# A change to a kernel

A Trainium2 kernel in raw Bass. Each change is traced through the code before it is run; then its result is given, and at the end why.

## The inputs

From the reference program:

~~~python
kernel_name = 'mk_flamingo_gated_d1_seqx_r4_e1a205'
~~~

The reference program's inputs, by name, type and shape:

~~~text
x: float32 [128, 128, 256]
ctx_1024: float32 [128, 128, 256]
g_xattn: float32 [1]
g_ffn: float32 [1]
L0_xattn_wq: float32 [256, 256]
L0_xattn_wk: float32 [256, 256]
L0_xattn_wv: float32 [256, 256]
L0_xattn_wo_w: float32 [256, 256]
L0_xattn_wo_b: float32 [256]
L0_ffn_w_router: float32 [256, 16]
L0_ffn_w_fc: float32 [16, 256, 128]
L0_ffn_w_gate: float32 [16, 256, 128]
L0_ffn_w_proj: float32 [16, 128, 256]
~~~

## The kernel

This version passes the check below. Parts that the changes do not touch are left out, as marked.

~~~python
from contextlib import ExitStack
import numpy as np
import concourse.bass as bass
from concourse import mybir
# ... lines 5 to 10 stand in the diff
P = 128
SEQS, SEQ, DIM = 128, 128, 256
HEADS = 16
DK = DIM // HEADS
WINDOW = 64
KC = DIM // P
PAIRS = SEQS // 2
UNITS = 8
EXPERTS, TOPK, HID = 16, 2, 128
CAP = TOPK * SEQ // EXPERTS
SLOTS = EXPERTS * CAP
GROUP = P // CAP
GROUPS = SEQS // GROUP
# ... lines 24 to 30 stand in the diff
    eng.wait_ge(sem, value)
class Pair:
    def __init__(self, i, c):
        self.i, self.c = i, c
    def __add__(self, d):
        return Pair(self.i, self.c + d)
    def __sub__(self, d):
        return Pair(self.i, self.c - d)
# ... lines 39 to 53 left out
    def landed(self):
        return (self.half + 1) * 16
def attention_block(nc, ctx, T, D):
    def sb(name, shape, dt=F32):
        return ctx.enter_context(nc.sbuf_tensor(name, shape, dt))
    def pb(name):
        return ctx.enter_context(nc.psum_tensor(name, [P, 512], F32))
    def sem(name):
        return ctx.enter_context(nc.semaphore(name))
    x_in_sb = sb("x_in_sb", [P, 2, 2, DIM])
# ... lines 64 to 75 left out
    ident = sb("ident_sb", [P, P])
# ... lines 77 to 115 left out
    logits = T["logits"]
# ... lines 117 to 128 left out
    M = {n: sem(n) for n in names}
    x_in = [sem("x_in0"), sem("x_in1")]
    c_in = [sem("c_in0"), sem("c_in1")]
    xr_in = [sem("xr_in0"), sem("xr_in1")]
    x1_out = [sem("x1_out0"), sem("x1_out1")]
    xn2_out = [sem("xn2_out0"), sem("xn2_out1")]
    def run(eng, step):
        for c in range(-3, 2):
            step(Pair(0, c))
        with eng.Fori(1, PAIRS // 2 - 2) as i:
            step(Pair(i, 0))
            step(Pair(i, 1))
        for c in range(PAIRS - 4, PAIRS + 2):
            step(Pair(0, c))
    block = ctx.enter_context(nc.Block())
    @block.sync
    def _(sp):
        for k, name in enumerate(("wq", "wk", "wv", "wo")):
            sp.dma_start(stage[:, k], D[name].rearrange("(k p) e -> p k e", p=P)).then_inc(M["wproj_in"], 16)
        for dst, name in ((cos, "cos"), (sin, "sin"), (band, "band"), (kmask, "kmask"), (ident, "ident")):
            sp.dma_start(dst[:], D[name]).then_inc(M["consts_in"], 16)
        sp.dma_start(wr[:, :, 0:EXPERTS], D["w_router"].rearrange("(k p) e -> p k e", p=P)).then_inc(M["consts_in"], 16)
        sp.dma_start(tb[:], D["wo_b"].partition_broadcast(P)).then_inc(M["consts_in"], 16)
        sp.dma_start(gates[:, 0:1], D["g_xattn"].partition_broadcast(P)).then_inc(M["consts_in"], 16)
        sp.dma_start(gates[:, 1:2], D["g_ffn"].partition_broadcast(P)).then_inc(M["consts_in"], 16)
        half = EXPERTS * 2 * HID
        flat = T["w_in"][:]
# ... lines 156 to 160 left out
        def step(s):
            n = s + 3
            if n.real:
                wait_for(sp, M["xn_done"], (n - 1).n)
                sp.dma_start(x_in_sb[:, n.par], D["x"][bass.ds(n.n * 2, 2)].rearrange("b t c -> t b c")) \
                    .then_inc(x_in[n.par], 16)
            n = s + 2
            if n.real:
                wait_for(sp, M["tc_done"], (n - 1).n)
                sp.dma_start(c_in_sb[:, n.par], D["ctx"][bass.ds(n.n * 2, 2)].rearrange("b t c -> t b c")) \
                    .then_inc(c_in[n.par], 16)
            n = s
            if n.real:
                wait_for(sp, M["xb_done"], (n - 1).n)
                sp.dma_start(xr_sb[:, n.par], D["x"][bass.ds(n.n * 2, 2)].rearrange("b t c -> t b c")) \
                    .then_inc(xr_in[n.par], 16)
            if s.beyond == -4:
                sp.dma_start(T["rev"][:], D["rev"]).then_inc(T["tables_in"], 16)
                sp.dma_start(T["before_f"][:], D["before"]).then_inc(T["tables_in"], 16)
            if isinstance(s.i, int) and 0 <= s.c - (PAIRS - 4) < len(expert_weights):
                dst, src = expert_weights[s.c - (PAIRS - 4)]
                sp.dma_start(dst, src).then_inc(T["w_landed"], 16)
            n = s - 2
            if n.real:
                sp.wait_ge(M["x1_done"], (n + 1).n)
                sp.dma_start(D["x1_d"][:, bass.ds(n.n * 2, 2)], x1[:, n.par]).then_inc(x1_out[n.par], 16)
                sp.wait_ge(M["xn2_done"], (n + 1).n)
                sp.dma_start(D["xn2_d"][:, bass.ds(n.n * 2, 2)], xn2[:, n.par]).then_inc(xn2_out[n.par], 16)
        run(sp, step)
        for q in x1_out + xn2_out:
            sp.wait_ge(q, 16 * (PAIRS // 2))
    @block.gpsimd
    def _(pool):
# ... lines 194 to 197 left out
        def residual(n):
            pool.wait_ge(xr_in[n.par], n.landed())
# ... lines 200 to 215 left out
        def rotate(n, a):
            qc, qs, rot = {"q": (q_cos, q_sin, q_rot), "k": (k_cos, k_sin, k_rot)}[a]
            pool.wait_ge(M[a + "_scaled"], (n + 1).n)
            for done in (a + "_hi_done", a + "_lo_done"):
                wait_for(pool, M[done], n.n)
            pool.tensor_tensor(rot[:, 0], qc[:, 0], qs[:, 1], ALU.subtract)
            pool.tensor_tensor(rot[:, 1], qc[:, 1], qs[:, 0], ALU.add).then_inc(M[a + "_rotated"], 1)
# ... lines 223 to 234 left out
        def step(s):
            if (s - 1).real:
                residual(s - 1)
            if (s + 2).real:
                scale_of_norm(s + 2)
            if (s + 1).real:
                rotate(s + 1, "q")
            if (s + 2).real:
                normed(s + 2)
            if (s + 1).real:
                rotate(s + 1, "k")
            if (s + 1).real:
                query_rest(s + 1)
            if (s - 1).real:
                scale_of_norm2(s - 1)
        run(pool, step)
    @block.scalar
    def _(act):
# ... lines 253 to 271 left out
        def copy_out_t(n, b):
            act.wait_ge(M["pv_done"], n.n * UNITS + 4 * b + 4)
            wait_for(act, M["o2_done"], n.n * 2 + b - 1)
            act.activation(out_t[:, b].rearrange("p i q -> p (i q)"), PO[:], ACT.Copy).then_inc(M["ot_copied"], 1)
        def input_head(n, a):
# ... lines 277 to 279 left out
            act.activation(hi[:].rearrange("p k b t -> p (k b t)"), F[:], ACT.Copy).then_inc(M[t + "_hi_done"], 1)
        def copy_normed2_t(n):
            act.wait_ge(M["x2t_done"], (n + 1).n)
            wait_for(act, M["rt_done"], n.n)
            act.activation(x2t[:].rearrange("p k b t -> p (k b t)"), F2[:], ACT.Copy).then_inc(M["x2t_copied"], 1)
        def copy_logits_t(n):
            act.wait_ge(M["rt_done"], (n + 1).n)
            wait_for(act, M["lg_done"], n.n)
            act.activation(lt_sb[:], F2[0:64, 0:SEQ], ACT.Copy).then_inc(M["lt_copied"], 1)
        def copy_values(n):
# ... lines 290 to 292 left out
            act.activation(v_aug[:, n.par, :, :, 0:DK].rearrange("p b h d -> p (b h) d"),
                           F0[:].rearrange("p (h d) -> p h d", d=DK), ACT.Copy).then_inc(M["v_ready"], 1)
        def attention_head(n):
            act.wait_ge(M["at_done"], (n + 1).n)
            wait_for(act, M["wo_done"], n.n)
            act.activation(at_hi[:].rearrange("p k b t -> p (k b t)"), F1[:], ACT.Copy).then_inc(M["at_hi_done"], 1)
        def query_head(n):
            wait_for(act, M["scores_done"], (n - 1).n * UNITS)
            act.wait_ge(M["q_rotated"], (n + 1).n)
            act.activation(q_hi[:, n.par].rearrange("p k b t -> p (k b t)"),
                           q_rot[:].rearrange("p k t -> p (k t)"), ACT.Copy).then_inc(M["q_hi_done"], 1)
# ... lines 304 to 311 left out
        def step(s):
            for k in range(UNITS):
                n, u = (s, k - 1) if k else (s - 1, UNITS - 1)
                if n.real:
                    exp_unit(n, u)
                if k == 0 and (s + 1).real:
                    input_head(s + 1, "x")
                if k == 5 and (s + 1).real:
                    copy_values(s + 1)
                if k == 5 and (s - 1).real:
                    attention_head(s - 1)
                n, u = (s, k - 2) if k >= 2 else (s - 1, k + UNITS - 2)
                if n.real:
                    copy_unit(n, u)
                if k == 1 and (s + 1).real:
                    input_head(s + 1, "c")
                if k == 1 and (s - 2).real:
                    copy_normed2_t(s - 2)
                if k == 2 and (s - 1).real:
                    copy_out_t(s - 1, 1)
                if k == 2 and (s - 2).real:
                    copy_logits_t(s - 2)
                if k == 4 and (s + 1).real:
                    query_head(s + 1)
                if k == 5 and (s + 1).real:
                    key_head(s + 1)
                if k == 6 and s.real:
                    copy_out_t(s, 0)
                if s.beyond == 0 and k == 5:
                    early = T["scaled"][:, 0:EARLY].rearrange("p b e -> p (b e)")
                    act.wait_ge(M["soft_step"], 2)
                    act.activation(early, early, ACT.Exp).then_inc(M["soft_exp"], 1)
        run(act, step)
    @block.vector
    def _(dve):
        dve.memset(wr[:, :, EXPERTS:32], 0.0).then_inc(M["setup_dve"], 1)
        dve.wait_ge(M["gate_tanh"], 1)
        dve.tensor_scalar(tb[:], tb[:], gates[:, 2:3], None, ALU.mult).then_inc(M["tb_done"], 1)
        dve.wait_ge(M["w_split"], 1)
        dve.tensor_tensor(w_lo[:].rearrange("p a k e -> p (a k e)"), stage[:].rearrange("p a k e -> p (a k e)"),
                          w_hi[:].rearrange("p a k e -> p (a k e)").bitcast(F32), ALU.subtract).then_inc(M["w_split"], 1)
# ... lines 353 to 386 left out
        def norm_stats(n):
            dve.wait_ge(x_in[n.par], n.landed())
# ... lines 389 to 414 left out
        def residual(n):
            dve.wait_ge(M["wo_done"], (n + 1).n)
            dve.wait_ge(M["xb_done"], (n + 1).n)
            wait_for(dve, x1_out[n.par], (n - 2).landed())
            dve.scalar_tensor_tensor(out=x1[:, n.par].rearrange("p b c -> p (b c)"), in0=F0[:],
                                     scalar=gates[:, 2:3], in1=xb[:].rearrange("p b c -> p (b c)"),
                                     op0=ALU.mult, op1=ALU.add).then_inc(M["x1_done"], 1)
# ... lines 422 to 434 left out
        def normed2(n):
            dve.wait_ge(M["rstd2_done"], (n + 1).n)
            wait_for(dve, xn2_out[n.par], (n - 2).landed())
# ... lines 438 to 446 left out
        def early_softmax(part):
# ... lines 448 to 450 left out
            if part == 0:
                dve.wait_ge(M["logits_done"], EARLY // 2)
                dve.tensor_reduce(row[:, 0], early_logits, AX_X, ALU.max).then_inc(M["soft_step"], 1)
            if part == 1:
                dve.wait_ge(M["soft_step"], 1)
                dve.tensor_tensor(early, early_logits, per_seq(row[:, 0]), ALU.subtract).then_inc(M["soft_step"], 1)
            if part == 2:
                dve.wait_ge(M["soft_exp"], 1)
                dve.tensor_reduce(row[:, 1], early, AX_X, ALU.add).then_inc(M["soft_step"], 1)
                dve.wait_ge(M["soft_step"], 3)
                dve.reciprocal(row[:, 2], row[:, 1]).then_inc(M["soft_step"], 1)
            if part == 3:
                dve.wait_ge(M["soft_step"], 4)
                dve.tensor_tensor(early, early, per_seq(row[:, 2]), ALU.mult).then_inc(M["soft_step"], 1)
        def step(s):
# ... lines 466 to 504 left out
    def _(pe):
# ... lines 506 to 508 left out
        def split_matmul(out, lhs, rhs, first=True, last=True):
            (lh, ll), (rh, rl) = lhs, rhs
            pe.matmul(out, lh, rh, start=first, stop=False)
            pe.matmul(out, ll, rh, start=False, stop=False)
            return pe.matmul(out, lh, rl, start=False, stop=last)
        def scores(n, u):
            b, i = divmod(u, 4)
            U = n.n * UNITS + u
            if u == 0:
                for done in ("q_hi_done", "q_lo_done", "k_hi_done", "k_lo_done"):
                    pe.wait_ge(M[done], (n + 1).n)
            wait_for(pe, M["rowmax_done"], U - 1)
            rows = slice(32 * i, 32 * i + 32)
# ... lines 522 to 533 left out
        def values_unit(n, u):
# ... lines 535 to 541 left out
            for j in range(4):
                head = 8 * (j // 2) + 2 * i + j % 2
# ... lines 544 to 576 left out
        def context_t(n):
            pe.wait_ge(c_in[n.par], n.landed())
# ... lines 579 to 592 left out
        def logits_t(n):
            pe.wait_ge(M["lt_copied"], (n + 1).n)
            pe.sem_inc(M["pe_passed"], 1)
            pe.transpose(F2[:, 256:320], lt_sb[:], ident[0:64, 0:64]).then_inc(M["lg_done"], 1)
        def input_projection(n, a):
            F, w, hi, lo, t, done = {"q": (F0, 0, xt_hi, xt_lo, "xt", "qt_done"),
# ... lines 599 to 601 left out
            project(F, w, hi, lo).then_inc(M[done], 1)
# ... lines 603 to 609 left out
        def value_projection(n):
            for done in ("ct_hi_done", "ct_lo_done", "q_scaled"):
                pe.wait_ge(M[done], (n + 1).n)
# ... lines 613 to 628 left out
        def step(s):
# ... lines 630 to 660 left out
                if k == 7 and s.real:
                    first_untransposed(s)
        run(pe, step)
def routing_block(nc, ctx, T, D):
    def sb(name, shape, dt=F32):
        return ctx.enter_context(nc.sbuf_tensor(name, shape, dt))
    def sem(name):
        return ctx.enter_context(nc.semaphore(name))
# ... lines 669 to 690 stand in the diff
    heads_done, rests_pool = sem("heads_done"), sem("rests_pool")
    step_done, exp_done, tables_done, ranks_done = sem("step_done"), sem("exp_done"), sem("tables_done"), sem("ranks_done")
    block = ctx.enter_context(nc.Block())
    def per_seq(a):
        return a.rearrange("p (b o) -> p b o", o=1).broadcast_to([P, SEQS, EXPERTS])
    @block.sync
# ... lines 697 to 702 stand in the diff
        late = scaled[:, EARLY:SEQS].rearrange("p b e -> p (b e)")
        act.activation(late, late, ACT.Exp) \
            .then_inc(exp_done, 1)
        act.wait_ge(T["w_landed"], 16 * (2 * KC + 1))
        for c in range(CH):
            act.activation(w_hi[:, c], w_in[:, c], ACT.Copy).then_inc(heads_done, 1)
    @block.gpsimd
    def _(pool):
        for c in range(CH):
# ... lines 712 to 718 stand in the diff
        pe.wait_ge(step_done, 10)
        for c in range(BANKS):
            one = chosen[:, 0, c * NB:(c + 1) * NB].rearrange("p b e -> p (b e)")
            pe.matmul(ranks[c][:, 0:NB * EXPERTS], before[:], one, start=True, stop=True)
            last = pe.matmul(ranks[BANKS + c][:, 0:NB * EXPERTS], ones[:], one, start=True, stop=False)
        last.then_inc(ranks_done, 1)
        pe.wait_ge(step_done, 16)
        for c in range(BANKS):
# ... lines 727 to 730 left out
    def _(dve):
        count = [0]
        def then(instruction):
            count[0] += 1
            instruction.then_inc(step_done, 1)
            dve.wait_ge(step_done, count[0])
# ... lines 737 to 751 left out
        for k in range(TOPK):
# ... lines 753 to 756 left out
            then(dve.tensor_tensor(chosen[:, k], all_rev, per_seq(rev_e[:, k]), ALU.is_equal))
            if k == 0:
                then(dve.scalar_tensor_tensor(out=scaled[:].rearrange("p b e -> p (b e)"),
                                              in0=chosen[:, 0].rearrange("p b e -> p (b e)"), scalar=-4.0,
                                              in1=scaled[:].rearrange("p b e -> p (b e)"),
                                              op0=ALU.mult, op1=ALU.add))
        then(dve.tensor_scalar(weight[:], prob[:], gates[:, 3:4], 0.5, ALU.mult, ALU.mult))
# ... lines 764 to 1019 stand in the diff
        def split_matmul(out, lhs, rhs, first=True, last=True):
            (lh, ll), (rh, rl) = lhs, rhs
            pe.matmul(out, lh, rh, start=first, stop=False)
# ... lines 1023 to 1083 stand in the diff
        def sb(name, shape, dt=F32):
# ... lines 1085 to 1091 stand in the diff
        T["scaled"] = sb("scaled", [P, SEQS, EXPERTS])
        T["row"] = sb("row", [P, 3, SEQS])
        T["rev"], T["before_f"] = sb("rev_sb", [P, EXPERTS]), sb("before_f", [P, P])
        T["tables_in"] = outer.enter_context(nc.semaphore("tables_in"))
        T["w_landed"] = outer.enter_context(nc.semaphore("w_landed"))
        T["iota"], T["ident2"] = sb("iota_sb", [P, SLOTS]), sb("ident2", [P, P])
        with ExitStack() as ctx:
            T["w_in"] = ctx.enter_context(nc.sbuf_tensor("w_in", [P, size], F32))
# ... lines 1100 to 1107 stand in the diff
            expert_block(nc, ctx, T, D)
def kernel(**inputs):
    import concourse.bacc as bacc
    from concourse.bass_utils import run_bass_kernel_spmd
    a = {k: np.ascontiguousarray(v) for k, v in inputs.items()}
    wo = np.ascontiguousarray(
        a["L0_xattn_wo_w"].T.reshape(KC, 4, 2, DK, DIM).transpose(1, 0, 2, 3, 4).reshape(DIM, DIM))
    inv_freq = (1.0 / 10000.0 ** (np.arange(P, dtype=np.float32) / np.float32(P))).astype(np.float32)
    angle = inv_freq[:, None] * np.arange(SEQ, dtype=np.float32)[None, :]
    at = np.arange(P)
    arrays = {
        "x": a["x"], "ctx": a["ctx_1024"], "g_xattn": a["g_xattn"], "g_ffn": a["g_ffn"],
        "wq": np.ascontiguousarray(a["L0_xattn_wq"].T), "wk": np.ascontiguousarray(a["L0_xattn_wk"].T),
        "wv": np.ascontiguousarray(a["L0_xattn_wv"].T), "wo": wo, "wo_b": a["L0_xattn_wo_b"],
        "w_router": a["L0_ffn_w_router"], "w_fc": a["L0_ffn_w_fc"], "w_gate": a["L0_ffn_w_gate"],
        "w_proj": a["L0_ffn_w_proj"],
        "cos": np.cos(angle).astype(np.float32), "sin": np.sin(angle).astype(np.float32),
        "band": np.where(np.abs(at[:, None] - at[None, :]) <= WINDOW, 0.0, FAR).astype(np.float32),
        "kmask": np.stack([np.where(at // DK % 2 == e, -float(DK) ** 0.5, 0.0) for e in range(2)], 1).astype(np.float32),
# ... lines 1127 to 1133 stand in the diff
    D["out"] = nc.dram_tensor("out", [SEQS, SEQ, DIM], F32, kind="ExternalOutput").ap()
    flamingo_kernel(nc, D)
    r = run_bass_kernel_spmd(nc, [arrays], core_ids=[0])
    return r.results[0]["out"]
~~~

## The check

Each version is built for the chip and then run in the instruction-level simulator with its race detector on. The run must end, and the outputs must be finite and agree with the reference within bounds. A version can fail by a data race, a semaphore race, a deadlock, NaN or inf, wrong values, a read of memory that it has not written, or a refusal by the build. The simulator fills memory that was never written with NaN and refuses most reads of bytes that still belong to an earlier tile.

## Change 1, to the kernel above

~~~diff
--- before.py
+++ after.py
@@ -5,6 +5,7 @@
 F32 = mybir.dt.float32
 F32R = mybir.dt.float32r
 BF16 = mybir.dt.bfloat16
+I32 = mybir.dt.int32
 ALU = mybir.AluOpType
 ACT = mybir.ActivationFunctionType
 AX_X = mybir.AxisListType.X
@@ -24,7 +25,6 @@
 EPS = 1e-5
 FAR = float(2.0 ** 100)
 EARLY = SEQS - 4
-GONE = 1000.0
 def wait_for(eng, sem, value):
     if isinstance(value, int) and value <= 0:
         return
@@ -669,22 +669,22 @@
     NB = 32
     BANKS = SEQS // NB
     scaled, row = T["scaled"], T["row"]
-    equal = sb("equal", [P, SEQS, EXPERTS])
+    equal = sb("equal", [P, TOPK, SEQS, EXPERTS])
     chosen = sb("chosen", [P, TOPK, SEQS, EXPERTS], BF16)
     prob = sb("prob", [P, TOPK, SEQS])
     equal_b = sb("equal_b", [P, SEQS, EXPERTS], BF16)
     rev_b = sb("rev_b", [P, EXPERTS], BF16)
     rev_e = sb("rev_e", [P, TOPK, SEQS], BF16)
-    expert = sb("expert", [P, TOPK, SEQS])
     rank = sb("rank", [P, TOPK, SEQS])
-    gone = sb("gone", [P, TOPK, SEQS])
     kept = sb("kept", [P, TOPK, SEQS])
+    slot = sb("slot", [P, TOPK, SEQS])
+    seq_row = sb("seq_row_sb", [P, SEQS])
     rev, before_f = T["rev"], T["before_f"]
     before = sb("before_b", [P, P], BF16)
     ones = sb("ones_b", [P, P], BF16)
     ranks = [ctx.enter_context(nc.psum_tensor(f"ranks{i}", [P, 512], F32)) for i in range(TOPK * BANKS)]
     logits, gates = T["logits"], T["gates"]
-    dispatch_slot, collect_slot, weight = T["dispatch_slot"], T["collect_slot"], T["weight"]
+    place, collect_row, weight = T["place"], T["collect_row"], T["weight"]
     CH = T["chunks"]
     w_hi, w_lo, w_in = [T[w][:].rearrange("p (c n) -> p c n", c=CH) for w in ("we_hi", "we_lo", "w_in")]
     consts2_in = sem("consts2_in")
@@ -697,6 +697,7 @@
     def _(sp):
         sp.dma_start(T["iota"][:], D["iota_c"]).then_inc(consts2_in, 16)
         sp.dma_start(T["ident2"][:], D["ident"]).then_inc(consts2_in, 16)
+        sp.dma_start(seq_row[:], D["seq_row"]).then_inc(consts2_in, 16)
     @block.scalar
     def _(act):
         act.wait_ge(step_done, 2)
@@ -712,7 +713,7 @@
             pool.wait_ge(heads_done, c + 1)
             pool.tensor_tensor(w_lo[:, c], w_in[:, c], w_hi[:, c].bitcast(F32), ALU.subtract).then_inc(rests_pool, 1)
         pool.wait_ge(rests_pool, CH)
-        pool.wait_ge(consts2_in, 32)
+        pool.wait_ge(consts2_in, 48)
     @block.tensor
     def _(pe):
         pe.wait_ge(tables_done, 2)
@@ -764,256 +765,230 @@
         for k in range(TOPK):
             dve.wait_ge(ranks_done, k + 1)
             for c in range(BANKS):
-                last = dve.tensor_tensor(equal[:, c * NB:(c + 1) * NB],
-                                         ranks[k * BANKS + c][:, 0:NB * EXPERTS].rearrange("p (b e) -> p b e", e=EXPERTS),
-                                         chosen[:, k, c * NB:(c + 1) * NB], ALU.mult)
+                last = dve.scalar_tensor_tensor(
+                    out=equal[:, k, c * NB:(c + 1) * NB].rearrange("p b e -> p (b e)"),
+                    in0=ranks[k * BANKS + c][:, 0:NB * EXPERTS], scalar=1.0,
+                    in1=chosen[:, k, c * NB:(c + 1) * NB].rearrange("p b e -> p (b e)"),
+                    op0=ALU.add, op1=ALU.mult)
             then(last)
-            then(dve.tensor_reduce(rank[:, k], equal[:], AX_X, ALU.add))
-        then(dve.tensor_scalar(expert[:], rev_e[:], -1.0, float(EXPERTS), ALU.mult, ALU.add))
-        then(dve.tensor_scalar(gone[:], rank[:], CAP - 0.5, GONE, ALU.is_gt, ALU.mult))
-        then(dve.tensor_tensor(gone[:], gone[:], rank[:], ALU.add))
-        then(dve.scalar_tensor_tensor(out=dispatch_slot[:], in0=expert[:], scalar=float(CAP), in1=gone[:],
-                                      op0=ALU.mult, op1=ALU.add))
-        then(dve.tensor_scalar(kept[:], rank[:], CAP - 1.0, float(EXPERTS), ALU.min, ALU.mult))
-        then(dve.tensor_tensor(collect_slot[:], kept[:], expert[:], ALU.add))
+            then(dve.tensor_reduce(rank[:, k], equal[:, k], AX_X, ALU.add))
+        then(dve.tensor_tensor(place[:], equal[:, 0], equal[:, 1], ALU.add))
+        then(dve.tensor_scalar(kept[:], rank[:], float(CAP), float(EXPERTS), ALU.min, ALU.mult))
+        then(dve.tensor_tensor(slot[:], kept[:], rev_e[:], ALU.subtract))
+        dve.wait_ge(consts2_in, 48)
+        then(dve.tensor_tensor(collect_row[:], slot[:],
+                               seq_row[:].rearrange("p (o b) -> p o b", o=1).broadcast_to([P, TOPK, SEQS]), ALU.add))
+LOOP = 2 * GROUP
 class Unit:
     def __init__(self, i, c):
-        self.i, self.c = i + c // 2, c % 2
+        self.i, self.c = i + c // LOOP, c % LOOP
     def __sub__(self, d):
         return Unit(self.i, self.c - d)
     @property
     def n(self):
-        return self.i * 2 + self.c
+        return self.i * LOOP + self.c
     @property
     def group(self):
-        return self.i // (GROUP // 2)
+        return self.i * 2 + self.c // GROUP
+    @property
+    def side(self):
+        return self.c // GROUP
     @property
     def j(self):
-        return self.i % (GROUP // 2) * 2 + self.c
-    @property
-    def landed(self):
-        return (self.i + 1) * 16
+        return self.c % GROUP
+    def slot(self, ring):
+        return self.c % ring
+    def landed(self, ring, each=16):
+        return (self.i * (LOOP // ring) + self.c // ring + 1) * each
 def expert_block(nc, ctx, T, D):
-    LOAD, PICK, DISPATCH, SPLIT, GATE, HIDDEN, OUTPUT, FETCH, MIX, COLLECT = -14, -12, -10, -2, 0, 2, 4, 12, 14, 16
+    LOAD, PICK, DISPATCH, GATE, HIDDEN, OUTPUT, FETCH, COLLECT = -13, -11, -9, 0, 2, 3, 12, 14
+    FIRST, LAST = LOAD, SEQS + COLLECT
     def sb(name, shape, dt=F32):
         return ctx.enter_context(nc.sbuf_tensor(name, shape, dt))
     def sem(name):
         return ctx.enter_context(nc.semaphore(name))
     def pb(name):
         return ctx.enter_context(nc.psum_tensor(name, [P, 512], F32))
-    x_in_sb = T["scaled"][:].rearrange("p b e -> p (b e)")[:, 0:4 * DIM].rearrange("p (n c) -> p n c", c=DIM)
+    rings = T["scaled"][:].rearrange("p b e -> p (b e)").rearrange("p (a n c) -> p a n c", a=2, c=DIM)
+    x_in_sb, xr = rings[:, 0], rings[:, 1]
     x_hi = sb("x_hi", [P, 2, DIM], F32R)
     x_lo = sb("x_lo", [P, 2, DIM], F32R)
-    pick1 = sb("pick1", [P, 2, SLOTS])
     pick = sb("pick", [P, 2, SLOTS], F32R)
-    slots = sb("slots", [P, 2, KC, EXPERTS, GROUP, CAP])
-    s_hi = sb("s_hi", [P, 2, KC, 2, P], F32R)
-    s_lo = sb("s_lo", [P, 2, KC, 2, P], F32R)
+    s_hi = sb("s_hi", [P, 2, KC, EXPERTS, GROUP, CAP], F32R)
+    s_lo = sb("s_lo", [P, 2, KC, EXPERTS, GROUP, CAP], F32R)
     th = sb("th", [P, 2, 2, HID])
     gated = sb("gated", [P, 2, HID])
     hid = sb("hid", [P, 2, 2, HID])
     h_hi = sb("h_hi", [P, 2, 2, P], F32R)
     h_lo = sb("h_lo", [P, 2, 2, P], F32R)
     eo = sb("eo", [P, 2, 2, DIM])
-    e_in = sb("e_in", [P, 2, 2, DIM])
-    e_hi = sb("e_hi", [P, 2, 2, DIM], F32R)
-    e_lo = sb("e_lo", [P, 2, 2, DIM], F32R)
-    mix1 = sb("mix1", [P, SLOTS])
-    mix2 = sb("mix2", [P, SLOTS])
-    mix = sb("mix", [P, 2, SLOTS])
-    m_hi = sb("m_hi", [P, 2, 2, P], F32R)
-    m_lo = sb("m_lo", [P, 2, 2, P], F32R)
-    xr = sb("xr", [P, 4, DIM])
+    first = sb("first", [P, 2, DIM])
+    second = sb("second", [P, 2, DIM])
+    y_part = sb("y_part", [P, DIM])
     y_sb = sb("y_sb", [P, 2, DIM])
     ident, iota = T["ident2"], T["iota"]
-    dispatch_slot, collect_slot, weight = T["dispatch_slot"], T["collect_slot"], T["weight"]
+    place, collect_row, weight = T["place"], T["collect_row"], T["weight"]
     half = EXPERTS * 2 * HID
     w_gu = [T[w][:, 0:KC * half].rearrange("p (k n) -> p k n", k=KC) for w in ("we_hi", "we_lo")]
     w_down = [T[w][:, KC * half:] for w in ("we_hi", "we_lo")]
-    names = ("x_hi_done x_lo_done pick1_done pick_done ds_done slots_done s_hi_done s_lo_done gu_done th_done "
-             "gated_done hid_done ht_done h_hi_done h_lo_done eo_done eo_copied e_hi_done e_lo_done mix12_done "
-             "mix_done mt_done m_hi_done m_lo_done y_done out_done").split()
+    names = ("x_hi_done x_lo_done pick_done ds_done s_hi_done s_lo_done gu_done th_done "
+             "gated_done hid_done ht_done h_hi_done h_lo_done eo_done eo_copied y_part_done out_done").split()
     M = {n: sem(n) for n in names}
-    x_in = [sem("xn2_in0"), sem("xn2_in1")]
-    e_landed = [sem("e_in0"), sem("e_in1")]
-    x1_in = [sem("x1_in0"), sem("x1_in1")]
+    x_in = [sem(f"xn2_in{r}") for r in range(4)]
+    rows_in = [sem(f"rows_in{r}") for r in range(2)]
+    x1_in = [sem(f"x1_in{r}") for r in range(4)]
     eo_out = [sem("eo_out0"), sem("eo_out1")]
     y_out = [sem("y_out0"), sem("y_out1")]
     DS = [pb("DS0"), pb("DS1")]
-    HT, EO, MT, Y = pb("HT"), pb("EOB"), pb("MT"), pb("Y")
+    HT = [pb("HT0"), pb("HT1")]
+    EO = [pb("EO0"), pb("EO1")]
     GU = [pb("GU0"), pb("GU1")]
     block = ctx.enter_context(nc.Block())
+    def on_at(u):
+        return lambda lag: 0 <= u - lag < SEQS
     def run(eng, step):
-        lags = (LOAD, PICK, DISPATCH, SPLIT, GATE, HIDDEN, OUTPUT, FETCH, MIX, COLLECT)
-        cuts = sorted({e + x for x in lags for e in (0, 2, SEQS)})
-        for a, b in zip(cuts, cuts[1:]):
-            def on(lag):
-                return lag <= a and b <= SEQS + lag
-            if b - a <= 2:
-                for u in range(a, b):
-                    step(lambda lag: Unit(0, u - lag), on)
-            else:
-                with eng.Fori((a - LOAD) // 2, (b - LOAD) // 2) as i:
-                    for c in range(2):
-                        step(lambda lag: Unit(i, c - (lag - LOAD)), on)
+        head, tail = LOOP, SEQS - LOOP
+        for u in range(FIRST, head):
+            step(lambda lag: Unit(0, u - lag), on_at(u))
+        with eng.Fori(head // LOOP, tail // LOOP) as i:
+            for c in range(LOOP):
+                step(lambda lag: Unit(i, c - lag), lambda lag: True)
+        for u in range(tail, LAST):
+            step(lambda lag: Unit(0, u - lag), on_at(u))
+    def run_flat(eng, step):
+        for u in range(FIRST, LAST):
+            step(lambda lag: Unit(0, u - lag), on_at(u))
     def flat(a):
         return a.rearrange("p a b -> p (a b)")
+    def tokens(buf, n):
+        return buf[:, n.side, :, :, n.j].rearrange("p k e s -> p (k e) s")
     @block.sync
     def _(sp):
         def step(unit, on):
             n = unit(COLLECT)
             if on(COLLECT):
                 sp.wait_ge(M["out_done"], n.n + 1)
-                sp.dma_start(D["out"][bass.ds(n.n, 1)].rearrange("b t c -> t b c"), y_sb[:, n.c:n.c + 1]) \
-                    .then_inc(y_out[n.c], 16)
+                sp.dma_start(D["out"][bass.ds(n.n, 1)].rearrange("b t c -> t b c"),
+                             y_sb[:, n.slot(2):n.slot(2) + 1]).then_inc(y_out[n.slot(2)], 16)
             n = unit(LOAD)
             if on(LOAD):
-                wait_for(sp, M["x_hi_done"], n.n - 1)
-                sp.dma_start(x_in_sb[:, bass.ds(n.n % 4, 1)], D["xn2_d"][:, bass.ds(n.n, 1)]).then_inc(x_in[n.c], 16)
+                wait_for(sp, M["x_hi_done"], n.n - 3)
+                wait_for(sp, M["x_lo_done"], n.n - 3)
+                sp.dma_start(x_in_sb[:, n.slot(4):n.slot(4) + 1], D["xn2_d"][:, bass.ds(n.n, 1)]) \
+                    .then_inc(x_in[n.slot(4)], 16)
             n = unit(OUTPUT)
             if on(OUTPUT):
                 sp.wait_ge(M["eo_copied"], n.n + 1)
-                sp.dma_start(D["eo_d"][bass.ds(n.group * P, P), bass.ds(n.j * 2, 2)], eo[:, n.c]) \
-                    .then_inc(eo_out[n.c], 16)
+                sp.dma_start(D["eo_d"][n.group][:, n.j * 2:n.j * 2 + 2], eo[:, n.slot(2)]) \
+                    .then_inc(eo_out[n.slot(2)], 16)
             n = unit(FETCH)
             if on(FETCH):
-                for q in eo_out:
-                    sp.wait_ge(q, (n.group + 1) * (GROUP // 2) * 16)
-                wait_for(sp, M["e_lo_done"], n.n - 1)
-                sp.dma_start(e_in[:, n.c], D["eo_d"][bass.ds(n.n * CAP, CAP)]
-                             .rearrange("r e c -> (r e) c").rearrange("(h p) c -> p h c", h=2)).then_inc(e_landed[n.c], 16)
-                wait_for(sp, M["out_done"], n.n - 3)
-                sp.dma_start(xr[:, bass.ds(n.n % 4, 1)], D["x1_d"][:, bass.ds(n.n, 1)]).then_inc(x1_in[n.c], 16)
-        run(sp, step)
+                wait_for(sp, M["y_part_done"], n.n - 3)
+                sp.dma_start(xr[:, n.slot(4):n.slot(4) + 1], D["x1_d"][:, bass.ds(n.n, 1)]) \
+                    .then_inc(x1_in[n.slot(4)], 16)
+        run_flat(sp, step)
         for q in y_out:
             sp.wait_ge(q, 16 * (SEQS // 2))
     @block.gpsimd
     def _(pool):
         def step(unit, on):
-            n = unit(MIX)
-            if on(MIX):
-                pool.wait_ge(M["e_hi_done"], n.n + 1)
-                wait_for(pool, M["y_done"], n.n - 1)
-                pool.tensor_tensor(flat(e_lo[:, n.c]), flat(e_in[:, n.c]), flat(e_hi[:, n.c]).bitcast(F32),
-                                   ALU.subtract).then_inc(M["e_lo_done"], 1)
+            n = unit(FETCH)
+            if on(FETCH):
+                for q in eo_out:
+                    pool.wait_ge(q, (n.group + 1) * (GROUP // 2) * 16)
+                wait_for(pool, M["out_done"], n.n - 1)
+                for k, dst in ((0, first), (1, second)):
+                    pool.indirect_dma_start(
+                        out=dst[:, n.slot(2)], out_offset=None,
+                        in_=D["eo_d"][n.group].rearrange("r e c -> (r e) c"),
+                        in_offset=bass.IndirectOffsetOnAxis(ap=collect_row[:, k, n.n:n.n + 1], axis=0)) \
+                        .then_inc(rows_in[n.slot(2)], 16)
             n = unit(PICK)
             if on(PICK):
                 pool.wait_ge(M["x_hi_done"], n.n + 1)
                 wait_for(pool, M["ds_done"], n.n - 1)
-                pool.tensor_tensor(x_lo[:, n.c:n.c + 1], x_in_sb[:, bass.ds(n.n % 4, 1)],
-                                   x_hi[:, n.c:n.c + 1].bitcast(F32), ALU.subtract) \
-                    .then_inc(M["x_lo_done"], 1)
-            n = unit(SPLIT)
-            if on(SPLIT):
-                pool.wait_ge(M["s_hi_done"], n.n + 1)
-                wait_for(pool, M["gu_done"], n.n - 1)
-                src = slots[:, bass.ds(n.group % 2, 1), :, bass.ds(n.j * 2, 2)].rearrange("p o k e b s -> p (o k) e (b s)")
-                pool.tensor_tensor(s_lo[:, n.c], src, s_hi[:, n.c].bitcast(F32), ALU.subtract) \
-                    .then_inc(M["s_lo_done"], 1)
-        run(pool, step)
+                pool.tensor_tensor(x_lo[:, n.slot(2)], x_in_sb[:, n.slot(4)], x_hi[:, n.slot(2)].bitcast(F32),
+                                   ALU.subtract).then_inc(M["x_lo_done"], 1)
+        run_flat(pool, step)
     @block.scalar
     def _(act):
         def step(unit, on):
-            n = unit(MIX)
-            if on(MIX):
-                act.wait_ge(M["mt_done"], n.n + 1)
-                wait_for(act, M["y_done"], n.n - 1)
-                act.activation(flat(m_hi[:, n.c]), MT[:, 0:2 * P], ACT.Copy).then_inc(M["m_hi_done"], 1)
-                act.wait_ge(e_landed[n.c], n.landed)
-                act.activation(flat(e_hi[:, n.c]), flat(e_in[:, n.c]), ACT.Copy).then_inc(M["e_hi_done"], 1)
             n = unit(OUTPUT)
             if on(OUTPUT):
                 act.wait_ge(M["eo_done"], n.n + 1)
-                wait_for(act, eo_out[n.c], (n - 2).landed)
-                act.activation(flat(eo[:, n.c]), EO[:], ACT.Copy).then_inc(M["eo_copied"], 1)
+                wait_for(act, eo_out[n.slot(2)], (n - 2).landed(2))
+                act.activation(flat(eo[:, n.slot(2)]), EO[n.slot(2)][:], ACT.Copy).then_inc(M["eo_copied"], 1)
             n = unit(HIDDEN)
             if on(HIDDEN):
                 act.wait_ge(M["ht_done"], n.n + 1)
                 wait_for(act, M["eo_done"], n.n - 1)
-                act.activation(flat(h_hi[:, n.c]), HT[:, 0:2 * P], ACT.Copy).then_inc(M["h_hi_done"], 1)
+                act.activation(flat(h_hi[:, n.slot(2)]), HT[n.slot(2)][:, 0:2 * P], ACT.Copy) \
+                    .then_inc(M["h_hi_done"], 1)
             n = unit(PICK)
             if on(PICK):
-                act.wait_ge(x_in[n.c], n.landed)
+                act.wait_ge(x_in[n.slot(4)], n.landed(4))
                 wait_for(act, M["ds_done"], n.n - 1)
-                act.activation(x_hi[:, n.c:n.c + 1], x_in_sb[:, bass.ds(n.n % 4, 1)], ACT.Copy).then_inc(M["x_hi_done"], 1)
+                act.activation(x_hi[:, n.slot(2)], x_in_sb[:, n.slot(4)], ACT.Copy).then_inc(M["x_hi_done"], 1)
             n = unit(GATE)
             if on(GATE):
                 act.wait_ge(M["gu_done"], n.n + 1)
                 wait_for(act, M["gated_done"], n.n - 1)
-                act.activation(th[:, n.c], GU[n.c][:].rearrange("p (e f n) -> p e f n", e=2, f=2)[:, :, 0],
+                act.activation(th[:, n.slot(2)], GU[n.slot(2)][:].rearrange("p (e f n) -> p e f n", e=2, f=2)[:, :, 0],
                                ACT.Tanh, scale=0.5).then_inc(M["th_done"], 1)
-            n = unit(SPLIT)
-            if on(SPLIT):
-                act.wait_ge(M["slots_done"], (n.group + 1) * GROUP)
-                wait_for(act, M["gu_done"], n.n - 1)
-                src = slots[:, bass.ds(n.group % 2, 1), :, bass.ds(n.j * 2, 2)].rearrange("p o k e b s -> p (o k) e (b s)")
-                act.activation(s_hi[:, n.c], src, ACT.Copy).then_inc(M["s_hi_done"], 1)
             n = unit(DISPATCH)
             if on(DISPATCH):
                 act.wait_ge(M["ds_done"], n.n + 1)
-                if on(SPLIT):
-                    wait_for(act, M["s_lo_done"], n.n - GROUP)
-                dst = slots[:, bass.ds(n.group % 2, 1), :, :, bass.ds(n.j, 1)] \
-                    .rearrange("p o k e b s -> p (o k) e (b s)")
-                act.activation(dst, DS[n.c][:].rearrange("p (k e s) -> p k e s", k=KC, s=CAP), ACT.Copy) \
-                    .then_inc(M["slots_done"], 1)
+                wait_for(act, M["gu_done"], (n.group - 1) * GROUP)
+                act.activation(tokens(s_hi, n), DS[n.slot(2)][:].rearrange("p (k e s) -> p (k e) s", k=KC, s=CAP),
+                               ACT.Copy).then_inc(M["s_hi_done"], 1)
         run(act, step)
     @block.vector
     def _(dve):
         def step(unit, on):
-            n = unit(PICK)
-            if on(PICK):
-                wait_for(dve, M["pick_done"], n.n - 1)
-                dve.tensor_scalar(pick1[:, n.c], iota[:], dispatch_slot[:, 0, bass.ds(n.n, 1)], None, ALU.is_equal) \
-                    .then_inc(M["pick1_done"], 1)
-            n = unit(COLLECT)
-            if on(COLLECT):
-                dve.wait_ge(M["y_done"], n.n + 1)
-                dve.wait_ge(x1_in[n.c], n.landed)
-                wait_for(dve, y_out[n.c], (n - 2).landed)
-                dve.tensor_tensor(y_sb[:, n.c:n.c + 1], Y[:, 0:DIM].rearrange("p (o c) -> p o c", o=1),
-                                  xr[:, bass.ds(n.n % 4, 1)], ALU.add).then_inc(M["out_done"], 1)
-            n = unit(MIX)
-            if on(MIX):
-                dve.wait_ge(M["m_hi_done"], n.n + 1)
-                wait_for(dve, M["y_done"], n.n - 1)
-                dve.tensor_tensor(flat(m_lo[:, n.c]), MT[:, 0:2 * P], flat(m_hi[:, n.c]).bitcast(F32), ALU.subtract) \
-                    .then_inc(M["m_lo_done"], 1)
-            n = unit(FETCH)
-            if on(FETCH):
-                wait_for(dve, M["mix_done"], n.n)
-                for dst, k in ((mix1, 0), (mix2, 1)):
-                    last = dve.tensor_scalar(dst[:], iota[:], collect_slot[:, k, bass.ds(n.n, 1)],
-                                             weight[:, k, bass.ds(n.n, 1)], ALU.is_equal, ALU.mult)
-                last.then_inc(M["mix12_done"], 1)
             n = unit(HIDDEN)
             if on(HIDDEN):
                 dve.wait_ge(M["h_hi_done"], n.n + 1)
                 wait_for(dve, M["eo_done"], n.n - 1)
-                dve.tensor_tensor(flat(h_lo[:, n.c]), HT[:, 0:2 * P], flat(h_hi[:, n.c]).bitcast(F32), ALU.subtract) \
-                    .then_inc(M["h_lo_done"], 1)
+                dve.tensor_tensor(flat(h_lo[:, n.slot(2)]), HT[n.slot(2)][:, 0:2 * P],
+                                  flat(h_hi[:, n.slot(2)]).bitcast(F32), ALU.subtract).then_inc(M["h_lo_done"], 1)
+            n = unit(PICK)
+            if on(PICK):
+                wait_for(dve, M["ds_done"], n.n - 1)
+                dve.tensor_tensor(pick[:, n.slot(2)].rearrange("p (e s) -> p e s", s=CAP),
+                                  place[:, bass.ds(n.n, 1)].rearrange("p o (e s) -> p (o e) s", s=1)
+                                  .broadcast_to([P, EXPERTS, CAP]),
+                                  iota[:].rearrange("p (e s) -> p e s", s=CAP), ALU.is_equal) \
+                    .then_inc(M["pick_done"], 1)
+            n = unit(COLLECT)
+            if on(COLLECT):
+                dve.wait_ge(rows_in[n.slot(2)], n.landed(2, 32))
+                dve.wait_ge(x1_in[n.slot(4)], n.landed(4))
+                wait_for(dve, M["out_done"], n.n)
+                dve.scalar_tensor_tensor(out=y_part[:], in0=first[:, n.slot(2)],
+                                         scalar=weight[:, 0, bass.ds(n.n, 1)], in1=xr[:, n.slot(4)],
+                                         op0=ALU.mult, op1=ALU.add).then_inc(M["y_part_done"], 1)
             n = unit(GATE)
             if on(GATE):
-                gu = GU[n.c][:].rearrange("p (e f n) -> p e f n", e=2, f=2)
+                gu = GU[n.slot(2)][:].rearrange("p (e f n) -> p e f n", e=2, f=2)
                 dve.wait_ge(M["th_done"], n.n + 1)
                 wait_for(dve, M["hid_done"], n.n)
-                dve.scalar_tensor_tensor(out=gated[:], in0=th[:, n.c], scalar=1.0, in1=gu[:, :, 0],
+                dve.scalar_tensor_tensor(out=gated[:], in0=th[:, n.slot(2)], scalar=1.0, in1=gu[:, :, 0],
                                          op0=ALU.add, op1=ALU.mult).then_inc(M["gated_done"], 1)
                 dve.wait_ge(M["gated_done"], n.n + 1)
                 wait_for(dve, M["ht_done"], n.n - 1)
-                dve.tensor_tensor(hid[:, n.c], gated[:], gu[:, :, 1], ALU.mult).then_inc(M["hid_done"], 1)
-            n = unit(FETCH)
-            if on(FETCH):
-                dve.wait_ge(M["mix12_done"], n.n + 1)
-                wait_for(dve, M["mt_done"], n.n - 1)
-                dve.tensor_tensor(mix[:, n.c], mix1[:], mix2[:], ALU.add).then_inc(M["mix_done"], 1)
-            n = unit(PICK)
-            if on(PICK):
-                dve.wait_ge(M["pick1_done"], n.n + 1)
-                wait_for(dve, M["ds_done"], n.n - 1)
-                dve.scalar_tensor_tensor(out=pick[:, n.c], in0=iota[:], scalar=dispatch_slot[:, 1, bass.ds(n.n, 1)],
-                                         in1=pick1[:, n.c], op0=ALU.is_equal, op1=ALU.add) \
-                    .then_inc(M["pick_done"], 1)
+                dve.tensor_tensor(hid[:, n.slot(2)], gated[:], gu[:, :, 1], ALU.mult).then_inc(M["hid_done"], 1)
+            n = unit(COLLECT)
+            if on(COLLECT):
+                dve.wait_ge(M["y_part_done"], n.n + 1)
+                wait_for(dve, y_out[n.slot(2)], (n - 2).landed(2))
+                dve.scalar_tensor_tensor(out=y_sb[:, n.slot(2)], in0=second[:, n.slot(2)],
+                                         scalar=weight[:, 1, bass.ds(n.n, 1)], in1=y_part[:],
+                                         op0=ALU.mult, op1=ALU.add).then_inc(M["out_done"], 1)
+            n = unit(DISPATCH)
+            if on(DISPATCH):
+                dve.wait_ge(M["s_hi_done"], n.n + 1)
+                dve.tensor_tensor(tokens(s_lo, n), DS[n.slot(2)][:].rearrange("p (k e s) -> p (k e) s", k=KC, s=CAP),
+                                  tokens(s_hi, n).bitcast(F32), ALU.subtract).then_inc(M["s_lo_done"], 1)
         run(dve, step)
     @block.tensor
     def _(pe):
@@ -1023,61 +998,49 @@
             pe.matmul(out, ll, rh, start=False, stop=False)
             return pe.matmul(out, lh, rl, start=False, stop=last)
         def step(unit, on):
+            n = unit(OUTPUT)
+            if on(OUTPUT):
+                for done in ("h_hi_done", "h_lo_done"):
+                    pe.wait_ge(M[done], n.n + 1)
+                wait_for(pe, M["eo_copied"], n.n - 1)
+                for e in range(2):
+                    at = n.j * (2 * DIM) + e * DIM
+                    last = split_matmul(EO[n.slot(2)][:, e * DIM:(e + 1) * DIM],
+                                        [h[:, n.slot(2), e] for h in (h_hi, h_lo)],
+                                        [w[:, at:at + DIM] for w in w_down])
+                last.then_inc(M["eo_done"], 1)
+            n = unit(HIDDEN)
+            if on(HIDDEN):
+                pe.wait_ge(M["hid_done"], n.n + 1)
+                wait_for(pe, M["h_lo_done"], n.n - 1)
+                for e in range(2):
+                    last = pe.transpose(HT[n.slot(2)][:, e * P:(e + 1) * P], hid[:, n.slot(2), e], ident[:])
+                last.then_inc(M["ht_done"], 1)
+            n = unit(GATE)
+            if on(GATE):
+                for done in ("s_hi_done", "s_lo_done"):
+                    pe.wait_ge(M[done], (n.group + 1) * GROUP)
+                wait_for(pe, M["hid_done"], n.n - 1)
+                for e in range(2):
+                    at = n.j * (4 * HID) + e * 2 * HID
+                    for k in range(KC):
+                        last = split_matmul(GU[n.slot(2)][:, e * 2 * HID:(e + 1) * 2 * HID],
+                                            [t[:, n.side, k, n.j * 2 + e].rearrange("p b s -> p (b s)")
+                                             for t in (s_hi, s_lo)],
+                                            [w[:, k, at:at + 2 * HID] for w in w_gu], k == 0, k == KC - 1)
+                last.then_inc(M["gu_done"], 1)
             n = unit(DISPATCH)
             if on(DISPATCH):
                 pe.wait_ge(M["pick_done"], n.n + 1)
                 pe.wait_ge(M["x_hi_done"], n.n + 1)
                 pe.wait_ge(M["x_lo_done"], n.n + 1)
-                wait_for(pe, M["slots_done"], n.n - 1)
+                wait_for(pe, M["s_lo_done"], n.n - 1)
                 for k in range(KC):
-                    out = DS[n.c][:, k * SLOTS:(k + 1) * SLOTS]
-                    pe.matmul(out, x_hi[:, n.c, k * P:(k + 1) * P], pick[:, n.c], start=True, stop=False)
-                    last = pe.matmul(out, x_lo[:, n.c, k * P:(k + 1) * P], pick[:, n.c], start=False, stop=True)
+                    out = DS[n.slot(2)][:, k * SLOTS:(k + 1) * SLOTS]
+                    pe.matmul(out, x_hi[:, n.slot(2), k * P:(k + 1) * P], pick[:, n.slot(2)], start=True, stop=False)
+                    last = pe.matmul(out, x_lo[:, n.slot(2), k * P:(k + 1) * P], pick[:, n.slot(2)],
+                                     start=False, stop=True)
                 last.then_inc(M["ds_done"], 1)
-            n = unit(COLLECT)
-            if on(COLLECT):
-                for done in ("e_hi_done", "e_lo_done", "m_hi_done", "m_lo_done"):
-                    pe.wait_ge(M[done], n.n + 1)
-                wait_for(pe, M["out_done"], n.n)
-                for h in range(2):
-                    last = split_matmul(Y[:, 0:DIM], [m[:, n.c, h] for m in (m_hi, m_lo)],
-                                        [e[:, n.c, h] for e in (e_hi, e_lo)], h == 0, h == 1)
-                last.then_inc(M["y_done"], 1)
-            n = unit(MIX)
-            if on(MIX):
-                pe.wait_ge(M["mix_done"], n.n + 1)
-                wait_for(pe, M["m_lo_done"], n.n)
-                for h in range(2):
-                    last = pe.transpose(MT[:, h * P:(h + 1) * P], mix[:, n.c, h * P:(h + 1) * P], ident[:])
-                last.then_inc(M["mt_done"], 1)
-            n = unit(OUTPUT)
-            if on(OUTPUT):
-                for done in ("h_hi_done", "h_lo_done"):
-                    pe.wait_ge(M[done], n.n + 1)
-                wait_for(pe, M["eo_copied"], n.n)
-                for e in range(2):
-                    last = split_matmul(EO[:, e * DIM:(e + 1) * DIM], [h[:, n.c, e] for h in (h_hi, h_lo)],
-                                        [w[:, bass.ds(n.j * (2 * DIM) + e * DIM, DIM)] for w in w_down])
-                last.then_inc(M["eo_done"], 1)
-            n = unit(HIDDEN)
-            if on(HIDDEN):
-                pe.wait_ge(M["hid_done"], n.n + 1)
-                wait_for(pe, M["h_lo_done"], n.n)
-                for e in range(2):
-                    last = pe.transpose(HT[:, e * P:(e + 1) * P], hid[:, n.c, e], ident[:])
-                last.then_inc(M["ht_done"], 1)
-            n = unit(GATE)
-            if on(GATE):
-                for done in ("s_hi_done", "s_lo_done"):
-                    pe.wait_ge(M[done], n.n + 1)
-                wait_for(pe, M["hid_done"], n.n - 1)
-                for e in range(2):
-                    for k in range(KC):
-                        last = split_matmul(GU[n.c][:, e * 2 * HID:(e + 1) * 2 * HID],
-                                            [t[:, n.c, k, e] for t in (s_hi, s_lo)],
-                                            [w[:, k, bass.ds(n.j * (4 * HID) + e * 2 * HID, 2 * HID)] for w in w_gu],
-                                            k == 0, k == KC - 1)
-                last.then_inc(M["gu_done"], 1)
         run(pe, step)
 def flamingo_kernel(nc, D):
     with ExitStack() as outer:
@@ -1085,7 +1048,7 @@
             return outer.enter_context(nc.sbuf_tensor(name, shape, dt))
         D["x1_d"] = nc.dram_tensor("x1_d", [P, SEQS, DIM], F32).ap()
         D["xn2_d"] = nc.dram_tensor("xn2_d", [P, SEQS, DIM], F32).ap()
-        D["eo_d"] = nc.dram_tensor("eo_d", [SEQS * CAP, EXPERTS, DIM], F32).ap()
+        D["eo_d"] = [nc.dram_tensor(f"eo_d{g}", [P, EXPERTS, DIM], F32).ap() for g in range(GROUPS)]
         T = {"gates": sb("gates", [P, 4]), "logits": sb("logits", [P, SEQS, EXPERTS])}
         size = KC * EXPERTS * 2 * HID + EXPERTS * DIM
         T["chunks"] = size // 1024
@@ -1100,8 +1063,9 @@
             attention_block(nc, ctx, T, D)
         T["we_lo"] = sb("we_lo", [P, size], F32R)
         T["we_hi"] = sb("we_hi", [P, size], F32R)
-        for name in ("dispatch_slot", "collect_slot", "weight"):
-            T[name] = sb(name, [P, TOPK, SEQS])
+        T["place"] = T["logits"]
+        T["collect_row"] = sb("collect_row", [P, TOPK, SEQS], I32)
+        T["weight"] = sb("weight", [P, TOPK, SEQS])
         with ExitStack() as ctx:
             routing_block(nc, ctx, T, D)
         with ExitStack() as ctx:
@@ -1127,7 +1091,8 @@
         "ident": np.eye(P, dtype=np.float32),
         "rev": np.broadcast_to(EXPERTS - np.arange(EXPERTS, dtype=np.float32), (P, EXPERTS)).copy(),
         "before": (at[:, None] < at[None, :]).astype(np.float32),
-        "iota_c": np.broadcast_to(np.arange(SLOTS, dtype=np.float32), (P, SLOTS)).copy(),
+        "iota_c": np.broadcast_to(np.arange(SLOTS, dtype=np.float32) % CAP + 1.0, (P, SLOTS)).copy(),
+        "seq_row": np.broadcast_to(np.arange(SEQS) % GROUP * float(SLOTS), (P, SEQS)).astype(np.float32),
     }
     nc = bacc.Bacc("TRN2", target_bir_lowering=False, num_devices=1)
     D = {n: nc.dram_tensor(n, v.shape, F32, kind="ExternalInput").ap() for n, v in arrays.items()}
~~~

### Trace

1. Hunks in order.
- Constants: `I32` added, `GONE` dropped.
- Routing buffers: `equal` gains a TOPK axis. `slot` and `seq_row` are new, `expert` and `gone` are removed, and `place`/`collect_row` replace the two slot tensors.
- Routing DMAs: a third one on `consts2_in`; the pool wait goes from 32 to 48.
- Routing tail: ranks get +1, `place` is a sum, and `collect_row` is int32.
- `Unit`: period 16, with `side`, `j`, `slot(ring)` and `landed(ring, each)`.
- Expert block: new lags; x_in and xr rings of 4 inside `scaled`; `s_hi`/`s_lo` hold two whole groups; HT and EO double-banked; the mix matmul is replaced by two indirect DMAs and two DVE multiply-adds.
- Top level: `eo_d` becomes 16 DRAM tensors and `place` aliases `logits`. Host: new `iota_c` and `seq_row`.

2. Routing arithmetic. `op0=ALU.add, op1=ALU.mult` with scalar 1.0 gives r+1 at the chosen expert and 0 elsewhere. `place` adds k=0 and k=1. The k=0 choice is pushed down by `scalar=-4.0`, so the experts differ and nothing overlaps. `iota_c` is s%16+1. For r=3, `is_equal` fires at s=3; for an unchosen expert 0 matches none of 1..16; for r=16, 17 matches none, so the token is dropped.

3. Gather row. `kept` = min(r+1,16)*16, and `rev_e` = 16-e, so `slot` = min(r,15)*16+e. The removed code gave min(r,15)*16+e too. `seq_row` adds (b%8)*256, so the maximum is 7*256+255 = 2047 of 2048 rows. The values are exact integers, so the int32 write is exact.

4. Are the new routing reads ready? `seq_row` lands under `consts2_in`: three DMAs, 48, and `dve.wait_ge(consts2_in, 48)` precedes the read. Only the total is waited for, so order among the three is irrelevant. Each VectorE op takes one PSUM input (`ranks`) and one SBUF input, which the Trainium skill's PSUM page allows. `place[:]` overwrites `logits`. The printed ACT and PE code does not read it here, and DVE ops are chained by `then`. The printed step waits (2, 10, 16) precede the altered tail. Whether omitted lines 737–756 use `equal` with its old shape cannot be seen.

5. SBUF in the expert block, in bytes. Outer: gates 16, logits 8192, scaled 8192, row 1536, rev 64, before_f 512, iota 1024, ident2 512 = 20048. we_lo+we_hi 2*49152 = 98304; collect_row+weight 2048. Subtotal 120400. Block: x_hi, x_lo, pick 6144; s_hi, s_lo 2*32768 = 65536; th 2048; gated 1024; hid 2048; h_hi, h_lo 4096; eo 4096; first, second 4096; y_part 1024; y_sb 2048 = 92160. Total 212560. The Trainium skill's SBUF page leaves 224-16 = 208 KiB = 212992. It fits by 432 bytes, less small alignment or builder constants. Tight, but inside. Routing is smaller: `equal` grows 8 KiB with no s buffers there. PSUM: DS, HT, EO and GU, two each = 8 banks.

6. Trip ranges. Head u=-13..15, Fori i=1..6 for u=16..111, tail 112..141. In the loop LOAD is 29..124 and COLLECT 2..97, all valid, so `lambda: True` holds. At c=0, i=1, OUTPUT is Unit(1,-3) = unit 13. `landed(2)` on Unit(0,-2) is (-8+7+1)*16 = 0, skipped. Pool and sync are unrolled, so `D["eo_d"][n.group]` has an integer index.

7. Deadlock? At u=20, PE OUTPUT is unit 17 and needs h_lo 17 (DVE step 19). HIDDEN unit 18 needs hid 18 (step 18). GATE unit 20 needs s of group 2, units through 23; DISPATCH 23 ran at step 14. DISPATCH unit 29 needs pick, x_hi and x_lo from step 18. So PE uses earlier steps only. ACT then follows PE: PICK 31 wants `ds_done` 30, met by PE at step 20. DVE follows both. Pool FETCH unit 8 wants `out_done` 7, unit 6, DVE step 20, and rows of group 1 (OUTPUT 15 at step 18). DVE COLLECT unit 6 wants rows fetched at step 18. Sync waits on ACT and DVE of step 20, while they need sync of step 18. All edges point backwards.

8. Tightest group reuse: DISPATCH unit 16 at u=7 overwrites side 0. ACT waits `gu_done` for (2-1)*8 = 8, met by GATE unit 7, placed earlier in the same PE step. `s_lo` has no own wait for this; `dve.wait_ge(M["s_hi_done"], n.n + 1)` carries it, since ACT increments after its gu wait. At u=0 GATE needs 8 dispatches; unit 7 went at u=-2.

9. PSUM banks. DS slot: PE waits `s_lo_done` n-1, so unit n-2 was read by ACT and DVE, and DVE reads after `s_hi_done`. HT: `h_lo_done` n-1. EO: `eo_copied` n-1. GU: `hid_done` n-1, with DVE after `th_done`. No two engines meet in one bank. Within a bank each half finishes accumulating before the next `start=True`, so cleared bits hurt nothing.

10. Can an x ring be overwritten early? LOAD n reuses slot n-4; waits for x_hi and x_lo at n-3 cover both readers. `xr`: `y_part_done` n-3 covers its only reader. `scaled` was last used in the routing block, before this block starts. `x_hi`/`x_lo`/`pick`: `ds_done` n-1, and PE waited for x_lo, so Pool's read of x_hi is covered too.

11. Gather hazards. `first`/`second` slot n-2 is freed by `out_done` n-1, after both multiply-adds. `rows_in` gets 32 per unit, and unit n+2 cannot be issued until n was consumed, so n=5 waits (2+1)*32 = 96 and only its own two DMAs can complete it. `eo_out`: ACT waits for the earlier store on that slot before refilling `eo`, so one store is in flight per semaphore; group 0 waits 64 on each, four stores each. The separate DRAM tensor per group keeps later stores away from the gather. Indirect DMA belongs on GpSimd, as the Trainium skill says, and source offset is zero per tensor.

12. Layout and operands. `tokens` merges k and e: k stride 2048 = 16*128, legal. The stationary `s_hi[:, side, k, 2j+e]` is 128 contiguous columns (b s), so output row is b*16+s, matching step 3. `place` becomes [P,16,1] broadcast against iota [P,16,16].

13. Output. `y_part` is single: `out_done` n guards its write and `y_part_done` n+1 its read. `y_sb` waits for `y_out`. Result is x1 + w0*first + w1*second, the removed mix matmul plus x1.

14. Weighing: no ordering or arithmetic fault found. The riskiest access is the gather from `eo_d`, closed by `pool.wait_ge(q, (n.group + 1) * (GROUP // 2) * 16)`. Residual risk is the 432-byte space margin, which would be a build refusal. The forecast is a pass.

Verdict before the run: it passes the check (chance of passing: 80 in 100).

### Result

The version passed the check. It also gave the right result on a Trainium2 chip.

## Why change 1 passed

A near version was refused by the build:

~~~text
AssertionError: ran out of SBUF while allocating tensor eo (dt.float32[128, 2, 2, 256]); need 4096B, have 3328B (base=226016, top=229344)
  line 1101, in kernel: flamingo_kernel(nc, D)
  line 1073, in flamingo_kernel: expert_block(nc, ctx, T, D)
  line 825, in expert_block: eo = sb("eo", [P, 2, 2, DIM])
  line 809, in sb: return ctx.enter_context(nc.sbuf_tensor(name, shape, dt))
~~~

From that version to this one (the hunks that bear on the fault; 6 others are left out):

~~~diff
--- before.py
+++ after.py
@@ -812,5 +810,6 @@
     def pb(name):
         return ctx.enter_context(nc.psum_tensor(name, [P, 512], F32))
-    x_in_sb = T["scaled"][:].rearrange("p b e -> p (b e)")[:, 0:4 * DIM].rearrange("p (n c) -> p n c", c=DIM)
+    rings = T["scaled"][:].rearrange("p b e -> p (b e)").rearrange("p (a n c) -> p a n c", a=2, c=DIM)
+    x_in_sb, xr = rings[:, 0], rings[:, 1]
     x_hi = sb("x_hi", [P, 2, DIM], F32R)
     x_lo = sb("x_lo", [P, 2, DIM], F32R)
@@ -824,8 +823,7 @@
     h_lo = sb("h_lo", [P, 2, 2, P], F32R)
     eo = sb("eo", [P, 2, 2, DIM])
-    first = sb("first", [P, 4, DIM])
-    second = sb("second", [P, 4, DIM])
-    xr = sb("xr", [P, 4, DIM])
-    y_part = sb("y_part", [P, 2, DIM])
+    first = sb("first", [P, 2, DIM])
+    second = sb("second", [P, 2, DIM])
+    y_part = sb("y_part", [P, DIM])
     y_sb = sb("y_sb", [P, 2, DIM])
     ident, iota = T["ident2"], T["iota"]
@@ -838,5 +836,5 @@
     M = {n: sem(n) for n in names}
     x_in = [sem(f"xn2_in{r}") for r in range(4)]
-    rows_in = [sem(f"rows_in{r}") for r in range(4)]
+    rows_in = [sem(f"rows_in{r}") for r in range(2)]
     x1_in = [sem(f"x1_in{r}") for r in range(4)]
     eo_out = [sem("eo_out0"), sem("eo_out1")]
@@ -900,10 +897,11 @@
                 for q in eo_out:
                     pool.wait_ge(q, (n.group + 1) * (GROUP // 2) * 16)
-                wait_for(pool, M["out_done"], n.n - 3)
+                wait_for(pool, M["out_done"], n.n - 1)
                 for k, dst in ((0, first), (1, second)):
                     pool.indirect_dma_start(
-                        out=dst[:, n.slot(4)], out_offset=None, in_=rows,
+                        out=dst[:, n.slot(2)], out_offset=None,
+                        in_=D["eo_d"][n.group].rearrange("r e c -> (r e) c"),
                         in_offset=bass.IndirectOffsetOnAxis(ap=collect_row[:, k, n.n:n.n + 1], axis=0)) \
-                        .then_inc(rows_in[n.slot(4)], 16)
+                        .then_inc(rows_in[n.slot(2)], 16)
             n = unit(PICK)
             if on(PICK):
@@ -964,7 +962,8 @@
             n = unit(COLLECT)
             if on(COLLECT):
-                dve.wait_ge(rows_in[n.slot(4)], n.landed(4, 32))
+                dve.wait_ge(rows_in[n.slot(2)], n.landed(2, 32))
                 dve.wait_ge(x1_in[n.slot(4)], n.landed(4))
-                dve.scalar_tensor_tensor(out=y_part[:, n.slot(2)], in0=first[:, n.slot(4)],
+                wait_for(dve, M["out_done"], n.n)
+                dve.scalar_tensor_tensor(out=y_part[:], in0=first[:, n.slot(2)],
                                          scalar=weight[:, 0, bass.ds(n.n, 1)], in1=xr[:, n.slot(4)],
                                          op0=ALU.mult, op1=ALU.add).then_inc(M["y_part_done"], 1)
@@ -983,6 +982,6 @@
                 dve.wait_ge(M["y_part_done"], n.n + 1)
                 wait_for(dve, y_out[n.slot(2)], (n - 2).landed(2))
-                dve.scalar_tensor_tensor(out=y_sb[:, n.slot(2)], in0=second[:, n.slot(4)],
-                                         scalar=weight[:, 1, bass.ds(n.n, 1)], in1=y_part[:, n.slot(2)],
+                dve.scalar_tensor_tensor(out=y_sb[:, n.slot(2)], in0=second[:, n.slot(2)],
+                                         scalar=weight[:, 1, bass.ds(n.n, 1)], in1=y_part[:],
                                          op0=ALU.mult, op1=ALU.add).then_inc(M["out_done"], 1)
             n = unit(DISPATCH)
@@ -1065,5 +1064,5 @@
         T["we_lo"] = sb("we_lo", [P, size], F32R)
         T["we_hi"] = sb("we_hi", [P, size], F32R)
-        T["place"] = sb("place", [P, SEQS, EXPERTS])
+        T["place"] = T["logits"]
         T["collect_row"] = sb("collect_row", [P, TOPK, SEQS], I32)
         T["weight"] = sb("weight", [P, TOPK, SEQS])
~~~

The closest limit is SBUF space, and the rule deciding it comes from the message: every tensor must end by `top=229344`. The near version had reached `base=226016` when `eo` asked for 4096 bytes.

The printed allocations before that `eo` sum to 209488 bytes, so 16528 lie below or between them. The SBUF page's 16 KiB descriptor reserve likely explains 16384 of these, leaving 144. From `eo` onward the near version needed 20480 bytes, ending at 246496, which is 17152 too many.

The differing lines save 17408:
- `T["place"] = T["logits"]`: 8192.
- `xr` as the second half of `scaled`: 4096. The two rings fill its 8192 bytes exactly.
- `first` and `second` with two slots: 4096.
- a single `y_part`: 1024.

This version therefore ends at 229088, with 256 bytes spare.

The shorter rings need tighter waits, and they are present. `wait_for(pool, M["out_done"], n.n - 1)` frees the slot of unit n-2 before the gathers refill it. `wait_for(dve, M["out_done"], n.n)` holds the single `y_part` until the preceding unit's second multiply-add has read it. What dropping either wait would do is not run.

The trace in hindsight. Step 5 decided the space question; steps 10, 11 and 13 closed the buffer reuse. Its tensor sum of 212560 recounts correctly.

Step 5's "It fits by 432 bytes", repeated in step 14 as "the 432-byte space margin", is false as the margin: the message's base and top leave 256. The missing 176 are 144 bytes beyond the 16 KiB reserve and 32 between `top` and 224 KiB. Step 5 allowed for such constants without a figure.

The pass settles the space doubt and agrees with the ordering steps in the simulator; the reported chip run also gave the right result. Step 4 could not see whether left-out routing lines use `equal` in its old shape; the successful build and values settle that.

To carry over. When a rewrite adds large SBUF buffers, add every live tensor in bytes against the builder's real base and top; where space was won by shrinking a ring or sharing a buffer, check that the waits were tightened to the new slot count.
